# A change to a kernel

A Trainium2 kernel in Tile for eight cores. Each change is traced through the code before it is run; then its result is given, and at the end why.

## The inputs

From the reference program:

~~~python
kernel_name = 'mk_macaron_d1_jaxref_r8_440fea'
~~~

The reference program's inputs, by name, type and shape, before any split over the cores:

~~~text
L0_attn_x: bfloat16 [8, 256, 256]
L0_attn_Wq: bfloat16 [256, 256]
L0_attn_bq: bfloat16 [256]
L0_attn_Wk: bfloat16 [64, 256]
L0_attn_bk: bfloat16 [64]
L0_attn_Wv: bfloat16 [64, 256]
L0_attn_bv: bfloat16 [64]
L0_attn_Wo: bfloat16 [256, 256]
L0_attn_bo: bfloat16 [256]
L0_attn_q_gain: bfloat16 [16]
L0_ffn_router_w: bfloat16 [8, 256]
L0_ffn_gate_w: bfloat16 [8, 512, 256]
L0_ffn_up_w: bfloat16 [8, 512, 256]
L0_ffn_down_w: bfloat16 [8, 256, 512]
~~~

## The kernel

This version passes the check below. Parts that the changes do not touch are left out, as marked.

~~~python
import numpy as np
import concourse.bass as bass
import concourse.tile as tile
from concourse import mybir
from concourse.masks import make_identity
BF = mybir.dt.bfloat16
F32 = mybir.dt.float32
I32 = mybir.dt.int32
ALU = mybir.AluOpType
ACT = mybir.ActivationFunctionType
AX = mybir.AxisListType
NE, I, H, S = 8, 512, 256, 256
NH, NKV, HD = 16, 4, 16
NC = 4
LN_EPS = 1e-5
RMS_EPS = 1.1920929e-07
TOP_P = 0.9
GAIN_SAFE = 8.0
EXP_SET, SILU_SET = "natural_log_exp_and_others", "silu_and_others"
def input_shard_spec():
    all8 = ("core_a", "core_b", "hbm")
    return {
        "L0_attn_x": (all8, None, None),
        "L0_ffn_gate_w": (all8, None, None),
        "L0_ffn_up_w": (all8, None, None),
        "L0_ffn_down_w": (all8, None, None),
    }
def _rope_table():
    inv = 1.0 / 10000.0 ** (np.arange(0, HD, 2, dtype=np.float32) / HD)
    fr = np.outer(np.arange(S, dtype=np.float32), inv).astype(np.float32)
    c, s = np.cos(fr), np.sin(fr)
    return np.concatenate([c, c, s, -s], axis=1).astype(np.float32)
def _tie_table():
    t = np.zeros((128, NE, NE), np.float32)
    for e in range(NE):
        t[:, e, :e] = -1e-38
    return t.reshape(128, NE * NE)
class Buf:
    def __init__(self, plan, make, tag=None):
        self.plan, self.make, self.tag = plan, make, tag
        self._t = None
        self.writers, self.readers, self.users = [], [], 0
        self.held = False
        self.bank = None
    @property
    def t(self):
        if self._t is None:
            self._t = self.make()
        return self._t
    def __getitem__(self, k):
        return self.t[k]
class Op:
    __slots__ = ("eng", "dur", "fn", "alts", "deps", "bufs", "prio", "seq", "end", "start", "bl", "ndep", "kids", "ready", "name", "extra")
LAT = {"PE": 0.20, "ACT": 0.16, "DVE": 0.17, "POOL": 0.12, "DMA": 0.0, "SEND": 0.0, "REG": 0.0}
ORDER = ("DMA", "SEND", "REG", "PE", "DVE", "ACT", "POOL")
HOLD = 0.6
SLACK = 0.25
class Plan:
    def __init__(self, slots):
        self.ops, self.slots, self.prio, self.extra, self.slow = [], slots, 0, 0.0, 1.0
    def buf(self, make, tag=None, psum=False):
        b = Buf(self, make, tag)
        if psum:
            b.bank = ("", -1.0)
        return b
    def op(self, eng, dur, fn, r=(), w=(), after=(), hold=(), name="", extra=0.0):
        o = Op()
        o.alts = dict(zip(eng, dur)) if isinstance(eng, (list, tuple)) else None
        o.eng, o.dur = (eng[0], dur[0]) if o.alts else (eng, dur * self.slow if eng == "PE" else dur)
        o.fn, o.prio, o.seq, o.name, o.extra = fn, self.prio, len(self.ops), name, extra or self.extra
        deps = {id(a): a for a in after}
        for b in r:
            for p in b.writers:
                deps[id(p)] = p
        for b in w:
            for p in b.readers:
                deps[id(p)] = p
        o.deps = list(deps.values())
        o.bufs = list({id(b): b for b in (*r, *w, *hold)}.values())
        for b in o.bufs:
            b.users += 1
        for b in r:
            b.readers.append(o)
        for b in w:
            if b.readers:
                b.readers, b.writers = [], []
            b.writers.append(o)
        o.end = None
        self.ops.append(o)
        return o
    def run(self, warm=None, since=0.0, warm2=None, first=None, late={}, pace=0.11):
        for b in {id(b): b for o in self.ops for b in o.bufs if b.bank}.values():
            b.bank = ("", -1.0)
# ... lines 94 to 96 left out
        for o in self.ops:
            for d in o.deps:
                d.kids.append(o)
        for o in reversed(self.ops):
            o.bl = max(o.dur + max((LAT[o.eng] + k.bl for k in o.kids), default=0.0), o.extra)
        avail = {e: late.get(e, 0.0) for e in ORDER}
        pool = {e: [] for e in ORDER}
        slots = dict(self.slots)
        returns = []
        def enter(o):
            for e in o.alts or (o.eng,):
                pool[e].append(o)
        for o in self.ops:
            if o.ndep == 0:
                enter(o)
        t, done, order = 0.0, 0, []
        while done < len(self.ops):
# ... lines 114 to 117 left out
            for e in ORDER:
# ... lines 119 to 121 left out
                for o in pool[e]:
# ... lines 123 to 127 left out
                    for b in o.bufs:
                        if b.tag and not b.held:
                            need[b.tag] = need.get(b.tag, 0) + 1
                    if any(slots[k] < n for k, n in need.items()):
# ... lines 132 to 145 left out
                avail[e] = o.end
                order.append(o)
                done += 1
                progress = True
                for b in o.bufs:
                    if b.bank:
                        b.bank = (e, o.end + LAT[e])
                    if b.tag and not b.held:
                        b.held = True
                        slots[b.tag] -= 1
                    b.users -= 1
                    if b.tag and b.users == 0:
                        returns.append((o.end + LAT[e], b.tag))
                for k in o.kids:
                    lat = 0.0 if k.eng == e and e in ("PE", "DMA", "SEND") else 0.12 if k.eng == e else LAT[e] + 0.08 * (k.eng == "PE")
                    k.ready = max(k.ready, o.end + lat)
                    k.ndep -= 1
                    if k.ndep == 0:
                        enter(k)
            if not progress:
                nxt = [a for a in avail.values() if a > t + 1e-9]
                nxt += [o.ready for p in pool.values() for o in p if o.ready > t + 1e-9]
                nxt += [r[0] for r in returns if r[0] > t + 1e-9]
                nxt += [b.bank[1] for p in pool.values() for o in p for b in o.bufs if b.bank and b.bank[1] > t + 1e-9]
                assert nxt, ("plan: no op can run", slots, [(e, o.name, [b.tag for b in o.bufs if b.tag and not b.held]) for e in ORDER for o in pool[e]])
                t = min(nxt)
        if warm:
            fill, last = [], since
            if first:
                last = min(o.end for o in order if o.name == first)
                since = last
            for o in order:
# ... lines 178 to 184 left out
                for k in range(int((o.start - a - 0.1) / pace)):
                    w = Op()
                    w.eng, w.alts, w.fn, w.start, w.end, w.name, w.prio = "PE", None, warm, a + pace * k, a + pace * k + 0.066, "warm", 0
                    fill.append(w)
                last = o.end
            order = sorted(order + fill, key=lambda o: o.start)
        self.order, self.ops = order, []
        for o in order:
            o.fn(o.eng) if o.alts else o.fn()
def pe(*cols):
    return sum(max(c, 8) * 0.000513 + 0.0015 for c in cols)
def dve(n, rate=1.0):
    return 0.063 + n / 960.0 / rate
def act(n):
    return 0.055 + n / 1200.0
def pl(n):
    return 0.1 + n * 0.0022
def kernel(tc, ins, outs):
# ... lines 203 to 209 left out
    V, A, G, T = nc.vector, nc.scalar, nc.gpsimd, nc.tensor
    P = Plan({"gu": 3, "at": 4, "sg": 6, "a": 6})
# ... lines 212 to 217 left out
    ):
        cnt = [0]
        def sb(name, shape, dt=F32):
            cnt[0] += 1
            n = f"{name}_{cnt[0]}"
            return P.buf(lambda: cp.tile(shape, dt, name=n))
        def at(name, shape, dt=F32):
            return P.buf(lambda: pa.tile(shape, dt, name=name, tag="at"), "at", True)
        def gu(name, shape, dt=F32):
            return P.buf(lambda: pg.tile(shape, dt, name=name, tag="gu"), "gu", True)
        def ff(name):
            return P.buf(lambda: fp.tile([128, 4, 128], BF, name=name, tag=name), name)
        op = P.op
        def copy(n, dst, src, r, w, name="", first="DVE", rate=2):
            eng = ("DVE", "ACT") if first == "DVE" else ("ACT", "DVE")
            cost = {"DVE": dve(n, rate), "ACT": act(n)}
            op(eng, [cost[e] for e in eng],
               lambda e: V.tensor_copy(out=dst(), in_=src()) if e == "DVE" else A.copy(out=dst(), in_=src()), r=r, w=w, name=name)
# ... lines 236 to 249 left out
        def load(eng, buf, dst, src, at_us):
            eng.dma_start(out=dst, in_=src)
            arrive.append((at_us, buf))
        load(nc.sync, wg_n[0], wg_n[0][:], gv[:, 0:1], 2.2)
        load(nc.scalar, wu_n[0], wu_n[0][:], uv[:, 0:1], 2.72)
# ... lines 255 to 271 left out
        for us, buf in arrive:
            dma = op("DMA", us - last_at, lambda: None, w=[buf], after=[dma] if last_at else [])
            last_at = us
        tie = lambda: tab[:, 0:64].rearrange("p (a b) -> p a b", a=NE)
# ... lines 276 to 280 left out
        def f():
            G.memset(upper[:], 1.0)
            G.affine_select(out=upper[:], in_=upper[:], pattern=[[1, 128]], compare_op=ALU.is_gt, fill=0.0,
                            base=0, channel_multiplier=-1)
            G.iota(slot[:], pattern=[[1, 128], [0, NE]], base=1, channel_multiplier=0, allow_small_or_imprecise_dtypes=True)
        op("POOL", 2.2, f, w=[upper, slot], after=[])
        ones = sb("ones", [128, 128], BF)
        op("DVE", 0.15, lambda: V.memset(ones[:], 1.0), w=[ones])
        eps = sb("eps", [128, 1])
        op("DVE", 0.06, lambda: V.memset(eps[:], LN_EPS), w=[eps])
        act_set = [None]
        def use_set(name, after=()):
            act_set[0] = P.buf(None)
            return op("ACT", 1.3, lambda: A.preload_act_table_set(name), after=after, w=[act_set[0]], name="set")
        use_set(EXP_SET)
        mw = [sb(f"mw{c}", [128, 768], BF) for c in range(NC)]
        W = [cp.tile([128, NE, 768], BF, name=f"W{c}") for c in range(NC)]
        Wgu = [P.buf(None) for _ in range(NC)]
        Wd = [P.buf(None) for _ in range(NC)]
        every = [cp.tile([128, 8, H], BF, name=f"every{t}") for t in range(2)]
# ... lines 301 to 305 left out
        def send(dst, src, sem):
            inc = cc.remote_dma_broadcast_einops(dst, src, remote_sem=sem, repeat="R p f -> S p R f")
            waits.append((sem, inc, dst))
        def flush():
            for sem, inc, dst in waits:
                cc.wait_inc(sem, inc, acquire=[dst])
            waits.clear()
        sends = []
        def prep(c, lo, hi, sem, wbufs, us):
# ... lines 315 to 327 left out
            copy(n, lambda: mw[c][:, lo:hi], lambda: tp[:, lo // 128:hi // 128, :].rearrange("p a b -> p (a b)"), [tp], [mwb], f"mw{c}",
                 "DVE" if c == 0 else "ACT")
            sends.append(op("POOL", 0.05, lambda: send(W[c][:, :, lo:hi], mw[c][:, lo:hi], sem), r=[mwb], after=sends[-1:], name="send"))
            o = op("SEND", us, lambda: None, after=sends[-1:], w=wbufs, name="arrive")
            return o
        op("SEND", 5.1, lambda: None)
        prep(0, 0, 512, cc.sems[NC + 2], [Wgu[0]], 3.5)
        prep(0, 512, 768, cc.sems[0], [Wd[0]], 1.46)
        for c in range(1, NC):
            if c < NC - 1:
                prep(c, 0, 768, cc.sems[c], [Wgu[c], Wd[c]], 4.4)
            else:
                prep(c, 0, 512, cc.sems[c], [Wgu[c]], 2.95)
                prep(c, 512, 768, cc.sems[NC + 3], [Wd[c]], 1.46)
        arr = op("POOL", 0.0, flush, after=sends, name="flush")
        W_ready = arr
        cmask = sb("cmask", [128, 4, 128], BF)
# ... lines 345 to 349 left out
        def memsets():
# ... lines 351 to 356 left out
            for t in range(2):
# ... lines 358 to 361 left out
                G.memset(sqb[t][:], 16.0 * RMS_EPS)
        op("POOL", 5.0, memsets, w=[cmask, cmaskT, *qpad, *kpad, *vaug, *sqb], after=[arr], name="memsets")
        rwT = sb("rwT", [128, 2, 8])
        rwh, rwl = sb("rwh", [128, 2, 8], BF), sb("rwl", [128, 2, 8], BF)
        tpr = at("tpr", [128, 2, 8], BF)
        def f():
            for hc in range(2):
                T.transpose(tpr[:, hc, :], rwn[:, hc * 128:(hc + 1) * 128], ident[0:8, 0:8])
# ... lines 370 to 373 left out
        def f():
            for hc in range(2):
                T.matmul(srp[:], lhsT=ones[:], rhs=rwb[:, hc, :], start=(hc == 0), stop=(hc == 1))
        op("PE", 0.06, f, r=[ones, rwb], w=[srp], name="srp")
        op("DVE", dve(16), lambda: V.scalar_tensor_tensor(out=rwT[:], in0=srp[:].unsqueeze(1).to_broadcast([128, 2, 8]), scalar=-1.0 / H,
                                                         in1=rwb[:], op0=ALU.mult, op1=ALU.add), r=[srp, rwb], w=[rwT], name="rwT")
        def split(n, src, hi, lo, r, w):
            op("DVE", dve(n), lambda: V.tensor_copy(out=hi(), in_=src()), r=r, w=w, name="split")
            op("DVE", dve(n), lambda: V.tensor_tensor(out=lo(), in0=src(), in1=hi(), op=ALU.subtract), r=r + w, w=w, name="split")
        split(16, lambda: rwT[:], lambda: rwh[:], lambda: rwl[:], [rwT], [rwh, rwl])
        def rsqrt(n, out_, src, srcv, bias=None):
            op("ACT", 0.1 + n / 1200, lambda: A.activation(out=out_[:], in_=srcv(), func=ACT.Ln, bias=bias[:] if bias else 0.0, scale=1.0),
               r=[src, act_set[0]] + ([bias] if bias else []), w=[out_], name="ln")
            op("ACT", 0.1 + n / 1200, lambda: A.activation(out=out_[:], in_=out_[:], func=ACT.Exp, scale=-0.5), r=[out_, act_set[0]], w=[out_], name="rs")
        xns = []
        def normalise(src, srcv, mv, mvv, rs, rsv):
            xn = sb("xn", [128, H], BF)
            xns.append(op("DVE", dve(256), lambda: V.tensor_scalar(out=xn[:], in0=srcv(), scalar1=mvv(), scalar2=rsv(),
                                                                   op0=ALU.subtract, op1=ALU.mult), r=[src, mv, rs], w=[xn], name="xn"))
            return xn
        def ln_transposed(src, srcv, t):
            st, mv, rs = sb("lnst", [128, 6]), sb("lnmv", [128, 2]), sb("lnrs", [128, 1])
            op("DVE", dve(256), lambda: V.bn_stats(out=st[:], in_=srcv()), r=[src], w=[st], name="bn")
            op("DVE", 0.08, lambda: V.bn_aggr(out=mv[:], in_=st[:]), r=[st], w=[mv], name="aggr")
            rsqrt(1, rs, mv, lambda: mv[:, 1:2], eps)
            xn = normalise(src, srcv, mv, lambda: mv[:, 0:1], rs, lambda: rs[:, 0:1])
            tp = at("tpx", [128, 2, 128], BF)
            def f():
                for hc in range(2):
                    T.transpose(tp[:, hc, :], xn[:, hc * 128:(hc + 1) * 128], ident[:])
            op("PE", pe(128, 128), f, r=[xn, ident], w=[tp], name="tpx")
            xT = sb(f"xT{t}", [128, 2, 128], BF)
            copy(256, lambda: xT[:], lambda: tp[:], [tp], [xT], "xT", "ACT")
            return xT
        def router(lraw, lrawv, rs, n):
            lt, mx, pr, sm = sb("lt", [128, n, 8]), sb("rmx", [128, n]), sb("pe", [128, n, 8]), sb("sm", [128, n])
            op("DVE", dve(8 * n), lambda: V.tensor_copy(out=lt[:], in_=lrawv()), r=[lraw], w=[lt], name="lt")
            op("DVE", dve(8 * n), lambda: V.tensor_reduce(out=mx[:], in_=lt[:], axis=AX.X, op=ALU.max, negate=True), r=[lt], w=[mx], name="mx")
            lm = sb("lm", [128, n, 8])
            op("DVE", dve(8 * n), lambda: V.tensor_tensor(out=lm[:], in0=lt[:], in1=mx[:].unsqueeze(2).to_broadcast([128, n, 8]), op=ALU.add),
               r=[lt, mx], w=[lm], name="lm")
            prs = []
            for t in range(n):
                prs.append(op("ACT", 0.2, lambda t=t: A.activation(out=pr[:, t], in_=lm[:, t], func=ACT.Exp, scale=rs[:, t:t + 1]),
                              r=[lm, rs, act_set[0]], w=[pr], name="pr"))
            lgv = lambda: lt[:]
# ... lines 420 to 427 left out
            op("DVE", dve(64 * n), lambda: V.tensor_tensor(out=df[:], in0=df[:], in1=pj(), op=ALU.mult), r=[df, pr], w=[df])
            op("DVE", dve(64 * n), lambda: V.tensor_reduce(out=ex[:], in_=df[:], axis=AX.X, op=ALU.add), r=[df], w=[ex])
            op("DVE", dve(8 * n), lambda: V.tensor_reduce(out=sm[:], in_=pr[:], axis=AX.X, op=ALU.add), r=[pr], w=[sm])
            op("DVE", dve(n), lambda: V.tensor_scalar(out=thr[:], in0=sm[:], scalar1=TOP_P, scalar2=None, op0=ALU.mult), r=[sm], w=[thr])
            op("DVE", dve(n), lambda: V.reciprocal(out=rc[:], in_=sm[:]), r=[sm], w=[rc])
            keep, wq = [], []
            for t in range(n):
                k = sb("keep", [128, NE], BF)
                op("DVE", 0.08, lambda t=t, k=k: V.tensor_scalar(out=k[:], in0=ex[:, t], scalar1=thr[:, t:t + 1], scalar2=None,
                                                                op0=ALU.is_le), r=[ex, thr], w=[k])
                keep.append(k)
            late = []
            for t in range(n):
                w_ = sb("wq", [128, NE], BF)
                kp = sb("kp", [128, NE])
                def g(t=t, w_=w_, kp=kp):
                    op("DVE", 0.08, lambda: V.scalar_tensor_tensor(out=kp[:], in0=ex[:, t], scalar=thr[:, t:t + 1], in1=pr[:, t],
                                                                  op0=ALU.is_le, op1=ALU.mult), r=[ex, thr, pr], w=[kp])
                    op("DVE", 0.08, lambda: V.tensor_scalar(out=w_[:], in0=kp[:], scalar1=rc[:, t:t + 1], scalar2=0.5,
                                                           op0=ALU.mult, op1=ALU.mult), r=[kp, rc], w=[w_])
                late.append(g)
                wq.append(w_)
            return keep, wq, late, prs
        Pt = [sb(f"P{t}", [128, 128, NE], BF) for t in range(2)]
        PT = [sb(f"PT{t}", [128, NE, 128], BF) for t in range(2)]
        Pth = [[P.buf(None) for eh in range(2)] for t in range(2)]
        Pw = [sb(f"Pw{t}", [128, 128, NE], BF) for t in range(2)]
        xg = [[sb(f"xg{eh}{hc}", [128, 4, 128], BF) for hc in range(2)] for eh in range(2)]
        ysb = [sb(f"ysb{e}", [128, H], BF) for e in range(NE)]
        def positions(keep, t, prev):
            ps = at("pos", [128, NE])
            def f():
                T.matmul(ps[:], lhsT=upper[:], rhs=keep[:], start=True, stop=prev is None)
                if prev is not None:
                    T.matmul(ps[:], lhsT=ones[:], rhs=prev[:], start=False, stop=True)
            op("PE", 0.08, f, r=[upper, keep, ones] + ([prev] if prev is not None else []), w=[ps], name="pos")
            v = sb("v", [128, NE], BF)
            op("DVE", 0.08, lambda: V.scalar_tensor_tensor(out=v[:], in0=ps[:], scalar=1.0, in1=keep[:], op0=ALU.add, op1=ALU.mult),
               r=[ps, keep], w=[v], name="v")
            return v
        def overflow_flag(keep, unsafe=None):
            ps = at("cnt", [1, NE])
            def f():
                for t in range(2):
                    T.matmul(ps[:], lhsT=ones[:, 0:1], rhs=keep[t][:], start=(t == 0), stop=(t == 1))
            op("PE", 0.08, f, r=[ones, *keep], w=[ps], name="cnt")
            m, fl = sb("cmax", [1, 1]), sb("flag", [1, 1], I32)
            op("DVE", 0.08, lambda: V.tensor_reduce(out=m[:], in_=ps[:], axis=AX.X, op=ALU.max), r=[ps], w=[m])
            op("DVE", 0.08, lambda: V.tensor_scalar(out=fl[:], in0=m[:], scalar1=128.5, scalar2=unsafe[0:1, 0:1] if unsafe else None,
                                                           op0=ALU.is_gt, **({"op1": ALU.max} if unsafe else {})),
               r=[m] + ([unsafe] if unsafe else []), w=[fl])
            return fl
        def one_hot(v, t, behind=False):
            halves = [(0, 4), (4, 8)]
            for lo, hi in halves:
                P.prio = int(behind and lo > 0)
                op("DVE", dve(128 * (hi - lo), 2), lambda lo=lo, hi=hi: V.tensor_tensor(
                    out=Pt[t][:, :, lo:hi], in0=v[:, lo:hi].unsqueeze(1).to_broadcast([128, 128, hi - lo]), in1=slot[:, :, lo:hi], op=ALU.is_equal),
                    r=[v, slot], w=Pth[t][lo // 4:(hi + 3) // 4], name="P")
            P.prio = 0
        def gather_tokens(xn, first=()):
            gats, banks = [], [(at if k > (2 if first else 1) else gu)("xgp", [128, 128, 4]) for k in range(4)]
            for t in range(2):
                for k, ps in enumerate(banks):
                    eh, hc = k // 2, k % 2
                    gats.append(op("PE", pe(512), lambda t=t, eh=eh, hc=hc, ps=ps: T.matmul(
                        ps[:], lhsT=xn[t][:, hc * 128:(hc + 1) * 128], rhs=Pt[t][:, :, eh * 4:eh * 4 + 4], start=(t == 0), stop=(t == 1)),
                        r=[xn[t], Pth[t][eh]], w=[ps], after=first, name="gat", extra=32.0 - k))
                    if t:
                        copy(512, lambda eh=eh, hc=hc: xg[eh][hc][:].rearrange("p e s -> p s e"), lambda ps=ps: ps[:], [ps], [xg[eh][hc]], "xg",
                             "ACT" if hc == 0 else "DVE", 1)
            return gats
        def weighted(wq, t, bank, extra=0.0, after=(), eng="DVE"):
            op(eng, dve(1024, 2) if eng == "DVE" else 2.4, lambda: (V if eng == "DVE" else G).tensor_tensor(
                out=Pw[t][:], in0=Pt[t][:], in1=wq[:].unsqueeze(1).to_broadcast([128, 128, NE]), op=ALU.mult), r=[*Pth[t], wq] + ([b for x in xg for b in x] if after else []), w=[Pw[t]], name="Pw")
            tp, prio = bank("tpP", [128, NE, 128], BF), P.prio
            if t:
                P.prio = 0
            def f():
                for e in range(NE):
                    T.transpose(tp[:, e, :], Pw[t][:, :, e], ident[:])
            op("PE", pe(*[128] * 8), f, r=[Pw[t], ident], w=[tp], after=after, name="tpP", extra=extra)
            P.extra, most = 5.0, P.extra
            for k in range(2):
                q = slice(4 * k, 4 * k + 4)
                copy(512, lambda q=q: PT[t][:, q], lambda q=q: tp[:, q], [tp, *(b for x in xg for b in x)], [PT[t]], "PT", "ACT")
            P.prio, P.extra = prio, most
        class Experts:
            def __init__(self, tag, major, x=None):
                self.tag = tag
                self.accb = P.buf(lambda: pacc.tile([128, 2, 256], F32, name="acc" + tag, tag="acc"), psum=True)
                self.sgs = []
                self.y = {}
                self.count = [0] * NE
                self.first = True
                self.scattered = 0
                self.x, self.after = x, []
                for n, unit in enumerate(major):
                    self.unit(unit, n)
            def unit(self, unit, n):
                rest = 1.58 * (NE - n) + 2.0
                g, u = gu("g", [128, 4, 128]), gu("u", [128, 4, 128])
                sg, a = ff("sg"), ff("a")
                cs = sorted({c for e, c in unit})
                ehs = sorted({e // 4 for e, c in unit})
                src = [xg[eh][hc] for eh in ehs for hc in range(2)]
                def mm(dst, off):
                    for j, (e, c) in enumerate(unit):
                        for hc in range(2):
                            T.matmul(dst[:, j, :], lhsT=W[c][:, e, off + hc * 128:off + (hc + 1) * 128],
                                     rhs=xg[e // 4][hc][:, e % 4, :], start=(hc == 0), stop=(hc == 1))
                wr = [Wgu[c] for c in cs]
                go = op("PE", pe(*[128] * 8), lambda: mm(g, 0), r=wr + src, w=[g], after=[W_ready], name="g", extra=rest + 2.5)
                self.sgs += [op("ACT", act(512), lambda: A.activation(out=sg[:], in_=g[:], func=ACT.Silu), r=[g, act_set[0]], w=[sg], name="sg")]
                op("PE", pe(*[128] * 8), lambda: mm(u, 256), r=wr + src, w=[u], name="u", extra=rest + 2.0)
                op("DVE", dve(512), lambda: V.tensor_tensor(out=a[:], in0=sg[:], in1=u[:], op=ALU.mult), r=[sg, u], w=[a], name="a")
                if n == 5 and self.x is not None:
                    self.residual(self.x, go)
                pairs = sorted({e // 2 for e, c in unit})
                for p in pairs:
                    if p not in self.y:
                        self.y[p] = at("y", [128, 2, H])
                def down():
                    for j, (e, c) in enumerate(unit):
                        k = self.count[e]
                        self.count[e] += 1
                        T.matmul(self.y[e // 2][:, e % 2, :], lhsT=a[:, j, :], rhs=W[c][:, e, 512:768],
                                 start=(k == 0 and self.count[e ^ 1] == 0), stop=(k == NC - 1), skip_group_check=True)
                op("PE", pe(*[256] * 4), down, r=[a] + [Wd[c] for c in cs], w=[self.y[p] for p in pairs], name="down", extra=rest)
                for e, c in unit:
                    self.left = getattr(self, "left", [NC] * NE)
# ... lines 559 to 561 left out
            def finish(self, e):
# ... lines 563 to 568 left out
                def f():
                    for t in range(2):
                        T.matmul(self.accb[:, t, :], lhsT=PT[t][:, e, :], rhs=ysb[e][:],
                                 start=self.first, stop=last and t == 1, skip_group_check=True)
                        self.first = False
                op("PE", pe(256, 256), f, r=[*PT, ysb[e]], w=[self.accb], after=self.after, name="scat")
            def residual(self, x, go):
                def f():
                    T.matmul(self.accb[:].rearrange("p a b -> p (a b)"), lhsT=ident[:], rhs=x[:].rearrange("p a b -> p (a b)"),
                             start=True, stop=False, skip_group_check=True)
                self.first = False
                self.after = [op("PE", pe(512), f, r=[x, ident], w=[self.accb], after=[go], name="scat")]
        PARTS = [(0, 0, 128), (0, 128, 256), (1, 0, 256)]
        class ByTile(Experts):
            def finish(self, e):
                y = self.y[e // 2]
                rest = 1.58 * (NE - e) + 2.0
                op(("ACT", "DVE"), (act(256), dve(256)), lambda q: (V.tensor_copy if q == "DVE" else A.copy)(out=ysb[e][:], in_=y[:, e % 2, :]),
                   r=[y], w=[ysb[e]], name="ysb", extra=rest)
            def scatter(self, k):
                t, lo, hi = PARTS[k]
                acc = P.buf(lambda: pacc.tile([128, 128], F32, name="acco0", tag="acc"), psum=True) if k == 0 else at(f"acco{k}", [128, hi - lo])
                for e in range(NE):
                    op("PE", pe(hi - lo), lambda e=e: T.matmul(acc[:], lhsT=PT[t][:, e, :], rhs=ysb[e][:, lo:hi], start=(e == 0), stop=(e == NE - 1)),
                       r=[PT[t], ysb[e]], w=[acc], name="scat", extra=1.0 - 0.3 * k)
                return acc
            def add(self, k, acc):
                t, lo, hi = PARTS[k]
                op("DVE", dve(hi - lo), lambda: V.tensor_tensor(out=mine[t][:, lo:hi], in0=acc[:], in1=x2[t][:, lo:hi], op=ALU.add),
                   r=[acc, x2[t]], w=[mineh[k]], name=f"fin{k}", extra=2.0)
                op("POOL", 0.3, lambda: send(every[t][:, :, lo:hi], mine[t][:, lo:hi], outsem[k]), r=[mineh[k]], name="gather", extra=2.0)
        def warmer(name, pool=pacc, tag="acc"):
            b = P.buf(lambda: pool.tile([128, 512], F32, name=name, tag=tag))
            return lambda: T.matmul(b[:, 0:128], lhsT=ones[:], rhs=ones[:], start=True, stop=True)
        CHUNKED = [[(eh * 4 + j, c) for j in range(4)] for c in range(NC) for eh in range(2)]
        BY_EXPERT = [[(e, c) for c in range(NC)] for e in range(NE)]
        def load_flag(flag, after):
            got = []
            op("REG", 0.0, lambda: got.append(nc.values_load(flag[0:1, 0:1], min_val=0, max_val=1)), r=[flag], after=after, name="reg")
            return got
        def overflow(over, vs, wqs, xn, acc, more=lambda: None):
            with tc.If(over[0] > 0):
                use_set(SILU_SET)
                for t in range(2):
                    op("DVE", 0.08, lambda t=t: V.tensor_scalar(out=vs[t][:], in0=vs[t][:], scalar1=-128.0, scalar2=None, op0=ALU.add),
                       r=[vs[t]], w=[vs[t]])
                    one_hot(vs[t], t)
# ... lines 616 to 620 left out
                if late:
                    zero = sb("zero", [128, 1], BF)
                    V.memset(zero[:], 0.0)
                    acc = pa.tile([128, 2, 256], F32, name="acco", tag="at")
                    T.matmul(acc[:].rearrange("p a b -> p (a b)"), lhsT=ones[:], rhs=zero[:].to_broadcast([128, 512]), start=True, stop=False, skip_group_check=True)
                with tc.For_i(0, NE, 1) as e:
                    one = bass.ds(e, 1)
                    pick = lambda t: Pt[t][:, :, one].rearrange("p s o -> p (s o)")
                    ps = pg.tile([128, 2, 128], F32, name="xgp", tag="gu")
                    for hc in range(2):
                        for t in range(2):
                            T.matmul(ps[:, hc], lhsT=xn[t][:, hc * 128:(hc + 1) * 128], rhs=pick(t), start=(t == 0), stop=(t == 1))
                    V.tensor_copy(out=xge[:], in_=ps[:])
                    ps = pa.tile([128, 1], F32, name="wsp", tag="at")
                    tp = pa.tile([128, 2, 128], BF, name="tpP", tag="at")
                    for t in range(2):
                        T.matmul(ps[:], lhsT=pick(t), rhs=wqs[t][:, one], start=(t == 0), stop=(t == 1))
                        T.transpose(tp[:, t], pick(t), ident[:])
                    V.tensor_copy(out=wse[:], in_=ps[:])
                    V.tensor_copy(out=pte[:], in_=tp[:])
                    g = pg.tile([128, 4, 128], F32, name="g", tag="gu")
                    u = pg.tile([128, 4, 128], F32, name="u", tag="gu")
# ... lines 643 to 649 left out
                    y = pg.tile([128, H], F32, name="y", tag="gu")
# ... lines 651 to 655 left out
                if late:
                    for t in range(2):
                        V.tensor_tensor(out=x2[t][:], in0=acc[:, t, :], in1=x2[t][:], op=ALU.add)
                more()
                P.run()
        def ffn1_pre():
            tp = at("tpraw", [128, 2, 2, 128], BF)
            def f():
                for t in range(2):
                    for hc in range(2):
                        T.transpose(tp[:, t, hc, :], xin[:, t, hc * 128:(hc + 1) * 128], ident[:])
# ... lines 667 to 676 left out
            def f():
                for t in range(2):
                    for hc in range(2):
                        for k, w_ in enumerate((rwh, rwl)):
                            T.matmul(lg[:, t], lhsT=xr[:, t, hc, :], rhs=w_[:, hc, :], start=(hc == k == 0), stop=(hc == k == 1))
            op("PE", 0.25, f, r=[xr, rwh, rwl], w=[lg], name="lg")
            xn = [normalise(xin, lambda t=t: xin[:, t, :], mv, lambda t=t: mv[:, t, 0:1], rs, lambda t=t: rs[:, t:t + 1])
                  for t in range(2)]
            return xn, router(lg, lambda: lg[:], rs, 2)
        def ffn2_pre(yq, t):
            st, mv, rs = sb("lnst", [128, 6]), sb("lnmv", [128, 2]), sb("lnrs", [128, 1])
            op("DVE", dve(256), lambda: V.bn_stats(out=st[:], in_=yq[:, 0:256]), r=[yq], w=[st], name="bn")
            op("DVE", 0.08, lambda: V.bn_aggr(out=mv[:], in_=st[:]), r=[st], w=[mv], name="aggr")
            rsqrt(1, rs, mv, lambda: mv[:, 1:2], eps)
            keep, wq, late, prs = router(yq, lambda: yq[:, 256:264].unsqueeze(1), rs, 1)
            if t:
                nb, xn = sb("nb", [128, 1]), sb("xn", [128, H], BF)
                op("DVE", 0.07, lambda: V.scalar_tensor_tensor(out=nb[:], in0=mv[:, 0:1], scalar=-1.0, in1=rs[:], op0=ALU.mult, op1=ALU.mult),
                   r=[mv, rs], w=[nb], name="nb")
                xns.append(op("ACT", act(256), lambda: A.activation(out=xn[:], in_=yq[:, 0:256], func=ACT.Identity, scale=rs[:, 0:1], bias=nb[:]),
                              r=[yq, rs, nb], w=[xn], after=prs, name="xn"))
            else:
                xn = normalise(yq, lambda: yq[:, 0:256], mv, lambda: mv[:, 0:1], rs, lambda: rs[:, 0:1])
            op("ACT", act(256), lambda: A.copy(out=x2[t][:], in_=yq[:, 0:256]), r=[yq], w=[x2[t]], after=xns[-1:], name="x2")
            return xn, keep[0], wq[0], late[0], prs[0]
        kT = [sb("kT", [128, 256], BF)]
        kTh = [P.buf(None) for _ in range(2)]
# ... lines 704 to 709 left out
        def attn_weights():
            tp = gu("tpwa", [128, 2, 3, 128], BF)
            def f():
                for hc in range(2):
                    for r in range(2):
                        T.transpose(tp[:, hc, r, :], wq_n[:, r, hc * 128:(hc + 1) * 128], ident[:])
                    T.transpose(tp[:, hc, 2, :], wkv_n[:, hc * 128:(hc + 1) * 128], ident[:])
            op("PE", 0.4, f, r=[wq_n, wkv_n, ident], w=[tp])
            op("ACT", act(768), lambda: A.copy(out=wqkvT[:], in_=tp[:].rearrange("p a b c -> p a (b c)")), r=[tp], w=[wqkvT])
            op("DVE", 0.07, lambda: V.memset(gaink[:], 4.0), w=[gaink])
            op("DVE", 0.08, lambda: V.tensor_copy(out=gaink[:, 0:16], in_=gain_bf[:]), r=[gain_bf, gaink], w=[gaink])
        def out_weights():
            tp2 = gu("tpwo", [128, 2, 2, 128], BF)
            def f():
                for hc in range(2):
                    for r in range(2):
                        T.transpose(tp2[:, hc, r, :], wo_n[:, r, hc * 128:(hc + 1) * 128], ident[:])
# ... lines 727 to 729 left out
            def f():
                for eh in range(2):
                    for k in range(4):
                        T.matmul(w2[:, eh], lhsT=wo_n[:, k // 2, eh * 128:(eh + 1) * 128], rhs=(rwh, rwl)[k % 2][:, k // 2, :],
                                 start=(k == 0), stop=(k == 3))
                for hc in range(2):
                    T.matmul(bt[:, hc:hc + 1], lhsT=bo[:, hc * 128:(hc + 1) * 128], rhs=ones[0:1, 0:1], start=True, stop=True)
# ... lines 737 to 740 left out
            def f():
                for k in range(4):
                    T.matmul(c2[:], lhsT=bT[:, k // 2:k // 2 + 1], rhs=(rwh, rwl)[k % 2][:, k // 2, :], start=(k == 0), stop=(k == 3))
# ... lines 744 to 759 left out
        def qk(src, srcv, t, with_v=True):
# ... lines 761 to 763 left out
            for o_ in (qkv, qkva):
                op("PE", pe(384), lambda o_=o_: T.matmul(o_[:], lhsT=ones[0:1, :], rhs=bqkv[:], start=True, stop=False), r=[ones, bqkv], w=[o_], name="bias")
            for o_ in (qkv, qkva):
                def f(o_=o_):
                    for hc in range(2):
                        T.matmul(o_[:], lhsT=hT[:, hc, :], rhs=wqkvT[:, hc, :], start=False, stop=(hc == 1))
                op("PE", pe(384, 384), f, r=[hT, wqkvT], w=[o_], name="qkv")
            sq = sqb[t]
            op("ACT", act(320), lambda: A.activation(out=sq[:, :, 0:16], in_=qkva[:, 0:320].rearrange("p (a b) -> p a b", a=20), func=ACT.Square),
# ... lines 773 to 777 left out
            op("DVE", dve(320), lambda: V.tensor_tensor(out=ta[:], in0=qkz(), in1=rp(0, 16), op=ALU.mult), r=[qkv, tab], w=[ta], name="ta")
            op("DVE", dve(340), lambda: V.tensor_reduce(out=ss[:], in_=sq[:], axis=AX.X, op=ALU.add), r=[sq], w=[ss], name="ss")
            rsqrt(20, rr, ss, lambda: ss[:])
            op("DVE", dve(20), lambda: V.tensor_tensor(out=rr[:], in0=rr[:], in1=gaink[:], op=ALU.mult), r=[rr, gaink], w=[rr], name="gain")
            op("DVE", dve(160), lambda: V.tensor_tensor(out=tb[:, :, 0:8], in0=qkz()[:, :, 8:16], in1=rp(16, 24), op=ALU.mult),
               r=[qkv, tab], w=[tb], name="tb")
            op("DVE", dve(160), lambda: V.tensor_tensor(out=tb[:, :, 8:16], in0=qkz()[:, :, 0:8], in1=rp(24, 32), op=ALU.mult),
               r=[qkv, tab], w=[tb], name="tb")
            op("DVE", dve(320), lambda: V.tensor_tensor(out=ta[:], in0=ta[:], in1=tb[:], op=ALU.add), r=[ta, tb], w=[ta], name="rope")
            if with_v:
                op("ACT", act(64), lambda: A.copy(out=vaug[t][:, :, 0:16], in_=qkva[:, 320:384].rearrange("p (a b) -> p a b", a=4)),
# ... lines 789 to 797 left out
            def f():
                T.transpose(tp[:, 4, :], kpad[t][:].rearrange("p a b -> p (a b)"), ident[:])
                for r in range(4):
                    T.transpose(tp[:, r, :], qpad[t][:, r].rearrange("p a b -> p (a b)"), ident[:])
            op("PE", pe(*[128] * 5), f, r=[qpad[t], kpad[t], ident], w=[tp], name="tpq")
            copy(128, lambda: kT[0][:, t * 128:(t + 1) * 128], lambda: tp[:, 4, :], [tp], [kTh[t]], "kT")
            copy(512, lambda: qT[:], lambda: tp[:, 0:4, :], [tp], [qT], "qT", "ACT")
            return qT
        def true_max(src, srcv, t):
# ... lines 807 to 809 left out
            for g in range(4):
                for rp_ in range(0, 4, nr):
                    sps = gu("sps", [128, nr, nk * 128])
                    def f(g=g, rp_=rp_, sps=sps):
                        T.matmul(sps[:, :, t * 128:(t + 1) * 128], lhsT=ident[:], rhs=cmask[:, 0:nr, :],
                                 start=True, stop=False, skip_group_check=True)
                        for j in range(nr):
                            T.matmul(sps[:, j, :], lhsT=qT[32 * g:32 * g + 32, rp_ + j, :],
                                     rhs=kT[0][32 * g:32 * g + 32, 0:nk * 128],
                                     start=False, stop=(j == nr - 1), skip_group_check=True)
                    op("PE", pe(nr * 128, 512), f, r=[qT, *kTh[:nk], cmask, ident], w=[sps], name="sps")
                    op("DVE", dve(512), lambda g=g, rp_=rp_, sps=sps: V.tensor_reduce(
                        out=qpad[t][:, rp_:rp_ + nr, g, 16], in_=sps[:], axis=AX.X, op=ALU.max, negate=True),
                       r=[sps], w=[qpad[t]], name="max")
        exps = []
        def attention(src, srcv, t, qT2):
            nk = t + 1
            P.prio = 1
            xh, xl, xhT = sb("xh", [128, H], BF), sb("xl", [128, H], BF), sb("xhT", [128, 2, 128], BF)
            op(("ACT", "POOL"), (act(256), 0.6), lambda e: A.copy(out=xh[:], in_=srcv()) if e == "ACT" else G.tensor_copy(out=xh[:], in_=srcv()),
               r=[src], w=[xh], name="xh")
            op("POOL", 0.7, lambda: G.tensor_tensor(out=xl[:], in0=srcv(), in1=xh[:], op=ALU.subtract), r=[src, xh], w=[xl], name="xl")
            tpx = at("tpxh", [128, 2, 128], BF)
            def f():
                for hc in range(2):
                    T.transpose(tpx[:, hc, :], xh[:, hc * 128:(hc + 1) * 128], ident[:])
            op("PE", pe(128, 128), f, r=[xh, ident], w=[tpx], name="tpxh")
            copy(256, lambda: xhT[:], lambda: tpx[:], [tpx], [xhT], "xhT", "ACT")
            yq = at("yq", [128, 264])
            def f():
                T.matmul(yq[:], lhsT=ones[0:1, :], rhs=boc[:], start=True, stop=False, skip_group_check=True)
                T.matmul(yq[:, 256:264], lhsT=ones[0:1, :], rhs=bol[:], start=False, stop=False, skip_group_check=True)
                for x in (xh, xl):
                    T.matmul(yq[:, 0:256], lhsT=ident[:], rhs=x[:], start=False, stop=False, skip_group_check=True)
                for hc in range(2):
                    for w_ in (rwh, rwl):
                        T.matmul(yq[:, 256:264], lhsT=xhT[:, hc, :], rhs=w_[:, hc, :], start=False, stop=False, skip_group_check=True)
            op("PE", pe(264, 8, 256, 256, 8, 8, 8, 8) + 0.1, f, r=[ones, boc, bol, xh, xl, ident, xhT, rwh, rwl], w=[yq], name="yres")
            P.prio = 0
            pts = {}
            for g in range(4):
                for kt in reversed(range(nk)):
                    sps = gu("spt", [128, 4, 128])
                    op("PE", pe(512), lambda g=g, kt=kt, sps=sps: T.matmul(
                        sps[:], lhsT=kT[0][32 * g:32 * g + 32, kt * 128:(kt + 1) * 128], rhs=qT2[32 * g:32 * g + 32], start=True, stop=True),
                        r=[kTh[kt], qT2], w=[sps], name="spt", extra=90.0 - 10 * t - g)
                    pt = sb("pt", [128, 4, 128], BF)
                    exps.append(op("ACT", act(512), lambda pt=pt, sps=sps: A.activation(out=pt[:], in_=sps[:], func=ACT.Exp),
                                   r=[sps, act_set[0]], w=[pt], name="exp", extra=90.0 - 10 * t - g))
                    if kt == t and g % 2 == 0:
                        op("POOL", 0.58, lambda pt=pt: G.affine_select(out=pt[:], in_=pt[:], pattern=[[0, 4], [1, 128]],
                                                                      compare_op=ALU.is_ge, fill=0.0, base=0, channel_multiplier=-1),
                           r=[pt], w=[pt], name="aff")
                    elif kt == t:
                        op("DVE", dve(512, 2), lambda pt=pt: V.tensor_tensor(out=pt[:], in0=pt[:], in1=cmaskT[:], op=ALU.min),
                           r=[pt, cmaskT], w=[pt], name="mask")
                    pts[g, kt] = pt
            P.extra = 70.0 * t
            for h in range(2):
                ops = at("ops", [128, 8, 17])
                for g in range(2 * h, 2 * h + 2):
                    def f(g=g, ops=ops):
                        for r in range(4):
                            for kt in range(nk):
                                T.matmul(ops[:, 4 * (g % 2) + r, :], lhsT=pts[g, kt][:, r, :], rhs=vaug[kt][:, g, :],
                                         start=(kt == 0), stop=(kt == nk - 1))
                    op("PE", 0.12 * nk, f, r=[*[pts[g, kt] for kt in range(nk)], *vaug[:nk]], w=[ops], name="pv")
                rec, on = sb("rec", [128, 8]), sb("on", [128, 8, 16], BF)
                op("DVE", 0.11, lambda ops=ops, rec=rec: V.reciprocal(out=rec[:], in_=ops[:, :, 16]), r=[ops], w=[rec], name="rec")
                op("DVE", dve(128), lambda ops=ops, rec=rec, on=on: V.tensor_tensor(
                    out=on[:], in0=ops[:, :, 0:16], in1=rec[:].unsqueeze(2).to_broadcast([128, 8, 16]), op=ALU.mult), r=[ops, rec], w=[on], name="on")
                tp3 = at("tpo", [128, 128], BF)
                op("PE", pe(128), lambda on=on, tp3=tp3: T.transpose(tp3[:], on[:].rearrange("p a b -> p (a b)"), ident[:]), r=[on, ident], w=[tp3], name="tpo")
                oT = sb("oT", [128, 128], BF)
                copy(128, lambda oT=oT: oT[:], lambda tp3=tp3: tp3[:], [tp3], [oT], "oT")
                def f(h=h, oT=oT):
                    T.matmul(yq[:], lhsT=oT[:], rhs=woT[:, h, :], start=False, stop=False, skip_group_check=True)
                    T.matmul(yq[:, 256:264], lhsT=oT[:], rhs=wol[:, h, :], start=False, stop=(h == 1), skip_group_check=True)
                op("PE", pe(264, 8), f, r=[oT, woT, wol], w=[yq], name="yps")
            return yq
        x1 = sb("x1", [128, 2, H])
        x2 = [sb(f"x2_{t}", [128, H]) for t in range(2)]
        mine = [sb(f"mine{t}", [128, H], BF) for t in range(2)]
        mineh = [P.buf(None) for k in range(3)]
        outsem = [cc.sems[k] for k in (NC, NC + 1, NC + 4)]
        with tc.manual_schedule(engines={mybir.EngineType.PE, mybir.EngineType.Activation, mybir.EngineType.DVE, mybir.EngineType.Pool}):
            P.prio = 0
            xn, (keep, wq, late, pr) = ffn1_pre()
            use_set(SILU_SET, pr)
            v = [positions(keep[t], t, keep[0] if t else None) for t in range(2)]
            for t in range(2):
                one_hot(v[t], t)
            gats = gather_tokens(xn)
            P.prio = 1
            for g in late:
                g()
            P.prio = 0
            for t in range(2):
                weighted(wq[t], t, gu, 3.0, gats)
            P.prio = 1
            flag = overflow_flag(keep, bounds())
            P.prio = 0
            f1 = Experts("f1", CHUNKED, x=xin)
            flag = load_flag(flag, f1.sgs[-1:])
            attn_weights()
            P.extra = 30.0
            out_weights()
            P.extra = 0.0
            use_set(EXP_SET, f1.sgs)
            P.run(warmer("warm1"), 5.0)
            def args1(t):
                return f1.accb, lambda: f1.accb[:, t, :], t
            def copy1():
                op("ACT", act(512), lambda: A.copy(out=x1[:], in_=f1.accb[:]), r=[f1.accb], w=[x1], after=xns[-2:], name="x1")
            def more1():
                use_set(EXP_SET)
                for t in range(2):
                    true_max(*args1(t))
            overflow(flag, v, wq, xn, f1.accb, more1)
            pre = []
            qTs = {}
            for t in range(2):
                P.extra, P.prio = (0.0 if t else 60.0), t
                qTs[t] = qk(*args1(t))
            P.prio = 1
            P.extra = 0.0
            copy1()
            P.prio = 0
            exps.clear()
            P.slow = 1.5
            for t in range(2):
                yq = attention(x1, lambda t=t: x1[:, t, :], t, qTs[t])
                P.extra = 0.0 if t else 60.0
                pre.append(ffn2_pre(yq, t))
            P.extra = 0.0
            xn, keep, wq, late, pr = zip(*pre)
            use_set(SILU_SET, [*pr, xns[-1]])
            v = []
            for t in range(2):
                P.extra = 0.0 if t else 40.0
                v.append(positions(keep[t], t, keep[0] if t else None))
                one_hot(v[t], t, t == 0)
            P.extra = 0.0
            gats = gather_tokens(xn, exps)
            for t in range(2):
                P.prio, P.extra = 1, (0.0 if t else 30.0)
                late[t]()
                weighted(wq[t], t, at, 9.0 if t else 0.0, gats if t else (), "DVE" if t else "POOL")
                P.extra, P.slow = 0.0, 1.0
            P.prio = 1
            flag = overflow_flag(keep)
            P.prio = 0
            f2 = ByTile("f2", BY_EXPERT)
            accs = [f2.scatter(k) for k in range(2)]
            flag = load_flag(flag, f2.sgs[-1:])
            P.run(warmer("warm2", pg, "gu"), 0.0, warmer("warm3"), None, {"PE": 1.0})
            overflow(flag, v, wq, xn, None)
            for k in range(2):
                f2.add(k, accs[k])
            f2.add(2, f2.scatter(2))
            op("POOL", 0.0, flush, after=P.ops[-1:], name="flush")
            P.run()
        for t in range(2):
            (nc.sync, nc.scalar)[t].dma_start(out=out[:, t * 128:(t + 1) * 128, :].rearrange("r p h -> p r h"), in_=every[t][:])
        col.__exit__(None, None, None)
~~~

## The check

Each version is built for the chip and then run in the instruction-level simulator with its race detector on. The run must end, and the outputs must be finite and agree with the reference within bounds. A version can fail by a data race, a semaphore race, a deadlock, NaN or inf, wrong values, a read of memory that it has not written, or a refusal by the build. The simulator fills memory that was never written with NaN and refuses most reads of bytes that still belong to an earlier tile. Tile gives a tile its slot at its first write; tiles of one tag take their slots in the order in which the code first writes them, while other ready work may be reordered; a deadlock over slots is found when the kernel is built.

## Change 1, to the kernel above

~~~diff
--- before.py
+++ after.py
@@ -487,12 +487,15 @@
             P.prio = 0
         def gather_tokens(xn, first=()):
             gats, banks = [], [(at if k > (2 if first else 1) else gu)("xgp", [128, 128, 4]) for k in range(4)]
+            begun = set()
             for t in range(2):
                 for k, ps in enumerate(banks):
                     eh, hc = k // 2, k % 2
-                    gats.append(op("PE", pe(512), lambda t=t, eh=eh, hc=hc, ps=ps: T.matmul(
-                        ps[:], lhsT=xn[t][:, hc * 128:(hc + 1) * 128], rhs=Pt[t][:, :, eh * 4:eh * 4 + 4], start=(t == 0), stop=(t == 1)),
-                        r=[xn[t], Pth[t][eh]], w=[ps], after=first, name="gat", extra=32.0 - k))
+                    def f(t=t, eh=eh, hc=hc, ps=ps, k=k):
+                        T.matmul(ps[:], lhsT=xn[t][:, hc * 128:(hc + 1) * 128], rhs=Pt[t][:, :, eh * 4:eh * 4 + 4],
+                                 start=k not in begun, stop=k in begun)
+                        begun.add(k)
+                    gats.append(op("PE", pe(512), f, r=[xn[t], Pth[t][eh]], w=[ps], after=first, name="gat", extra=32.0 - k))
                     if t:
                         copy(512, lambda eh=eh, hc=hc: xg[eh][hc][:].rearrange("p e s -> p s e"), lambda ps=ps: ps[:], [ps], [xg[eh][hc]], "xg",
                              "ACT" if hc == 0 else "DVE", 1)
@@ -864,7 +867,7 @@
                         op("DVE", dve(512, 2), lambda pt=pt: V.tensor_tensor(out=pt[:], in0=pt[:], in1=cmaskT[:], op=ALU.min),
                            r=[pt, cmaskT], w=[pt], name="mask")
                     pts[g, kt] = pt
-            P.extra = 70.0 * t
+            P.extra = 66.0 + 4 * t
             for h in range(2):
                 ops = at("ops", [128, 8, 17])
                 for g in range(2 * h, 2 * h + 2):
@@ -939,14 +942,14 @@
             P.slow = 1.5
             for t in range(2):
                 yq = attention(x1, lambda t=t: x1[:, t, :], t, qTs[t])
-                P.extra = 0.0 if t else 60.0
+                P.extra = 64.0 if t else 60.0
                 pre.append(ffn2_pre(yq, t))
             P.extra = 0.0
             xn, keep, wq, late, pr = zip(*pre)
             use_set(SILU_SET, [*pr, xns[-1]])
             v = []
             for t in range(2):
-                P.extra = 0.0 if t else 40.0
+                P.extra = 62.0 if t else 40.0
                 v.append(positions(keep[t], t, keep[0] if t else None))
                 one_hot(v[t], t, t == 0)
             P.extra = 0.0
~~~

### Trace

1. The hunks in order.
   - Hunk 1, `gather_tokens`: adds a per-call set `begun`. The lambda becomes `f(t, eh, hc, ps, k)`, and `start`/`stop` come from `begun` instead of `t`. It touches the four `xgp` tiles (tags `gu` and `at`), written from `xn` and `Pt` and copied into `xg`.
   - Hunk 2, `attention`: `P.extra` for the pv/rec/on/tpo/oT/yps ops goes from 0 and 70 to 66 and 70.
   - Hunk 3, main body: `P.extra` over `ffn2_pre` for t=1 goes from 0 to 64. Over `positions`/`one_hot` for t=1 it goes from 0 to 62, with t=0 staying at 40. No shape, address, semaphore or tag changes.

2. Hunk 1, the flags by hand. Take k=0 with t=0 emitted first. `k not in begun` is true, so start is True; `k in begun` is false, so stop is False; then `begun.add(0)`. The t=1 call gets start False, stop True. With t=1 emitted first the roles swap, and the sum over both token tiles is the same. k=3 behaves the same way, because `begun` holds one entry per bank index.

3. Could a late-bound name give every closure the last k or ps? `def f(t=t, eh=eh, hc=hc, ps=ps, k=k)` binds all five per trip. `begun` and `xn` are locals of one call, so FFN1's set cannot leak into FFN2's. `alts` is None for `"PE"`, so `run` calls `o.fn()` with no argument, which matches f. The call happens in the final loop over `order`, once per op, so the set follows emission order rather than planning order.

4. Does emission order equal PE execution order here? The main program is under `manual_schedule` with PE listed, and the Trainium skill's PSUM page states that matmuls start and complete in program order. So the matmul that carries `start=True` is the first to land in its bank. Each `xgp` tile is 128×4 fp32 = 2048 bytes, exactly one bank. Clearing its bits, which that page says covers the whole bank and the written quadrants, therefore touches no other group.

5. Can the `xg` copy be planned after only one of the two matmuls? Both gat ops for a bank are created before its copy: t=0 in the first pass, t=1 just above the copy. `w=[ps]` appends each to `writers`, and no reader stands between them to reset the list. The copy's `r=[ps]` then depends on both. If t=1 runs first, the copy still waits for t=0. The gat of t=0 reads `xn[0]` and `Pth[0][eh]`, and that of t=1 reads `xn[1]` and `Pth[1][eh]`, so neither reads an unwritten half.

6. Why the flags matter: hunk 3 gives pos/one_hot of t=1 62 against 40 for t=0, so Pt[1] may now be ready before Pt[0]. With flags keyed on t, an early t=1 matmul would have been wiped by t=0's start. Hunk 1 closes that.

7. Hunk 3, `positions` with t=1 ahead of t=0: its r list includes `upper, keep, ones` plus `prev`. `keep[0]` must therefore be written before the t=1 matmul pair, whatever the priority. The two `pos` tiles are separate and each starts its own group inside a single f.

8. Hunk 2: could `yps` move ahead of `yres`? `yps` lists r `[oT, woT, wol]` and w `[yq]`, and `Plan.op` adds no edge between writers, so only timing keeps `yres` (start=True) first. For t=0, bl now adds up from hunk 3's 62 on `positions`/`one_hot` of t=1, whose `pos` reads `keep[0]`, back through part of the router and rsqrt, roughly 64 to 65 at `bn`. Adding yps, oT, tpo, on and rec puts pv near 67, so a floor of 66 barely moves it.

9. For t=1, pv keeps its 70 and `yres` keeps the 60 carried over from t=0. `yres` needs x1, xh, xl and xhT; `yps` needs exps of two head groups, pv, two DVE ops, a transpose and a copy. Both ranks on that path are nearly as before. The exact selection key in `run` is left out, so this closes on the size of the change rather than on an edge, and some risk stays.

10. Slots: can the new order stall the plan on `at` (4)? Around FFN2's start the possible holders are yq0, yq1, ops and tpo. `ops` is freed by rec/on and `tpo` by its copy; neither release needs another slot. yq0 may live longer because t=1's DVE ops now outrank t=0's router, but its readers (bn, lt, xn, x2) take no slot.

11. Next, `xgp` k=3 and `tpP` of t=0 also use `at`. The gats carry `after=exps`, so no gat precedes any exp. `tpP` of t=0 stays until the PT copies, which read every `xg` buffer and so need both tiles' gats. Worst case before yq1 is finished: yq1, xgp3, tpP0, with one slot left. `ops` takes it and gives it back after `on`, then `tpo`, then `pos`. Each is transient, so no cycle forms. `tpP` of t=1 comes after the gats, and `y` needs `xg`.

12. `gu` (3): all `spt` tiles are drained through exp before any gat, so three `xgp` banks cannot starve an `spt`. With t=1 first the banks wait for gat t=0, which needs only pos0 from `at`. The warm tiles' choice sits in left-out lines of `run`; nothing printed there changes.

13. Activation sets: `use_set(SILU_SET, [*pr, xns[-1]])` waits for the pr op of both tiles. All exps of a tile precede its `yq` reads and so its pr. Raising t=1 cannot put an Exp or Ln after the switch. `x2` and `ysb` are copies; the Trainium skill's ScalarE page says copy is in every set.

14. Weighing: no certain fault appears. The riskiest new access is a t=1 gat opening a bank before t=0's. It is closed by `start=k not in begun` evaluated in emission order, and by the copy's dependence on both writers. Leftover risk is the unordered `yres`/`yps` pair and the warm fills under a shifted plan. The forecast is a pass.

Verdict before the run: it passes the check (chance of passing: 85 in 100).

### Result

The version passed the check.

## Why change 1 passed

A near version read memory that it had not written, or went out of bounds:

~~~text
concourse.bass_interp.WorkerFailure: Worker process crashed during simulation: 1 (exit code 1), 2 (exit code 1), 3 (exit code 1), 4 (exit code 1), 5 (exit code 1), 6 (exit code 1), 7 (exit code 1), 8 (exit code 1)
Worker 1 raised RuntimeError: Attempt to read data for psum tensor xgp_1379 (id: 110) accessed memory that's potentially conflicting with
- spt_1163 (line 227, id: 98)
~~~

From that version to this one:

~~~diff
--- before.py
+++ after.py
@@ -488,10 +488,13 @@
         def gather_tokens(xn, first=()):
             gats, banks = [], [(at if k > (2 if first else 1) else gu)("xgp", [128, 128, 4]) for k in range(4)]
+            begun = set()
             for t in range(2):
                 for k, ps in enumerate(banks):
                     eh, hc = k // 2, k % 2
-                    gats.append(op("PE", pe(512), lambda t=t, eh=eh, hc=hc, ps=ps: T.matmul(
-                        ps[:], lhsT=xn[t][:, hc * 128:(hc + 1) * 128], rhs=Pt[t][:, :, eh * 4:eh * 4 + 4], start=(t == 0), stop=(t == 1)),
-                        r=[xn[t], Pth[t][eh]], w=[ps], after=first, name="gat", extra=32.0 - k))
+                    def f(t=t, eh=eh, hc=hc, ps=ps, k=k):
+                        T.matmul(ps[:], lhsT=xn[t][:, hc * 128:(hc + 1) * 128], rhs=Pt[t][:, :, eh * 4:eh * 4 + 4],
+                                 start=k not in begun, stop=k in begun)
+                        begun.add(k)
+                    gats.append(op("PE", pe(512), f, r=[xn[t], Pth[t][eh]], w=[ps], after=first, name="gat", extra=32.0 - k))
                     if t:
                         copy(512, lambda eh=eh, hc=hc: xg[eh][hc][:].rearrange("p e s -> p s e"), lambda ps=ps: ps[:], [ps], [xg[eh][hc]], "xg",
~~~

The weak place is the second `gather_tokens` call. The changed `P.extra` values (64.0, and 62.0 against 40.0) let the planner emit a t=1 gat before the t=0 gat of the same bank; no edge in `Plan.op` orders two writers. The group stays right because `start=k not in begun, stop=k in begun` is evaluated as `run` emits the ops. Whichever gat comes first therefore opens the bank, and the copy depends on both.

The near version has the same priorities but `start=(t == 0)`. Its message says a read for `xgp_1379` met bytes still belonging to `spt_1163`. `spt` and the k=0..2 banks share tag `gu`, and all gats come `after=first`, the exps. The message does not name the instruction, but the flags do not enter the plan, so with t=0 first in every bank both versions would emit the same instructions. One failed and one passed, so a t=1 gat with start False came first, and its accumulation read the old `spt` bytes. The deciding rule is from the PSUM page: without `first_mm`, a matmul accumulates where the bit is set, and `spt`'s matmul set those bits. On a chip (not run) the later t=0 start would then overwrite, losing t=1's term. The order kept before these priorities was one of timing.

The trace in hindsight. Steps 2 to 6 decided it, and the near run bears out step 6's suspicion that t=1 may go first.

Step 9 is false: "Both ranks on that path are nearly as before". For t=1 `yres` feeds `bn`, whose floor rose from 0 to 64, so the `bl` of `yres` is now above 64, where its 60 floor ruled before. That raises `yres`, the safe direction.

Step 8's "64 to 65" and "near 67" are estimates, and the selection key in `run` is left out; steps 10 and 11 argue slots without that order either. Step 10's list of `at` holders omits `tpxh`, and step 11's "one slot left" omits `yq0`, which the t=0 `x2` copy may still hold; neither makes a cycle, because the copies that free them take no slot. The pass settles the `yres`/`yps` order and the slot doubt for this emitted schedule only, not by an edge.

To carry over. When a priority change can reorder matmuls of one PSUM accumulation group that no edge orders, check that `start` follows emission order rather than a loop index, and that the reader depends on every matmul of the group.
